# A change to a kernel

A Trainium2 kernel in raw Bass. Each change is traced through the code before it is run; then its result is given, and at the end why.

## The inputs

From the reference program:

~~~python
kernel_name = 'mk_adaln_ffn_d4_seqx_r8_ae2f1e'
~~~

The reference program's inputs, by name, type and shape:

~~~text
x: float32 [128, 32, 512]
cond_128: float32 [128, 128]
fside_S_0: float32 [32]
L0_cond_W0: float32 [128, 128]
L0_cond_b0: float32 [128]
L0_cond_W1: float32 [128, 128]
L0_cond_b1: float32 [128]
L0_cond_W2: float32 [128, 8]
L0_cond_b2: float32 [8]
L0_cond_weight: float32 [8, 32, 32, 1]
L0_cond_bias_k: float32 [8, 32]
L0_ffn_W_base: float32 [512, 512]
L0_ffn_b_base: float32 [512]
L0_ffn_W_gate: float32 [8, 512]
L0_ffn_A: float32 [8, 16, 512]
L0_ffn_B: float32 [8, 512, 16]
L1_cond_weight: float32 [32, 8, 9]
L1_cond_c_weight: float32 [32, 128]
L1_ffn_W_base: float32 [512, 512]
L1_ffn_b_base: float32 [512]
L1_ffn_W_router: float32 [8, 512]
L1_ffn_A_stack: float32 [8, 16, 512]
L1_ffn_B_stack: float32 [8, 512, 16]
L2_cond_W0: float32 [128, 128]
L2_cond_b0: float32 [128]
L2_cond_W1: float32 [128, 128]
L2_cond_b1: float32 [128]
L2_cond_W2: float32 [128, 8]
L2_cond_b2: float32 [8]
L2_cond_weight: float32 [8, 32, 32, 1]
L2_cond_bias_k: float32 [8, 32]
L2_ffn_rmsnorm_weight: float32 [512]
L2_ffn_Wg: float32 [1376, 512]
L2_ffn_Wu: float32 [1376, 512]
L2_ffn_Wd: float32 [512, 1376]
L3_cond_W0: float32 [128, 128]
L3_cond_b0: float32 [128]
L3_cond_W1: float32 [128, 128]
L3_cond_b1: float32 [128]
L3_cond_W2: float32 [128, 8]
L3_cond_b2: float32 [8]
L3_cond_weight: float32 [8, 32, 32, 1]
L3_cond_bias_k: float32 [8, 32]
L3_ffn_base_W: float32 [512, 512]
L3_ffn_base_b: float32 [512]
L3_ffn_router_W: float32 [15, 512]
L3_ffn_router_b: float32 [15]
L3_ffn_A: float32 [8, 16, 512]
L3_ffn_B: float32 [8, 512, 16]
L3_ffn_expert_map: int32 [15]
~~~

## The kernel

This version passes the check below. Parts that the changes do not touch are left out, as marked.

~~~python
import concourse.bass as bass
from concourse import mybir
from contextlib import ExitStack
P = 128
SAMPLES, CH, H = 128, 32, 512
ROWS = SAMPLES * CH
TILES = ROWS // P
SPT = P // CH
KH = H // P
EXPERTS, RANK = 8, 16
ER = EXPERTS * RANK
ROUTED = 15
INNER = 1376
ICH = 344
NCH = INNER // ICH
IK = (INNER + P - 1) // P
ILAST = INNER - (IK - 1) * P
PH = 4
NJ = H // PH
TAPS = 9
MAGIC = 12582912.0
QMAX = 127.0
NLOG = {0: EXPERTS, 1: EXPERTS, 3: ROUTED}
PADLOG = {0: 8, 1: 8, 3: 16}
NW = {l: H + ER + PADLOG[l] for l in (0, 1, 3)}
SCALING = {0: 1.0, 1: 2.0, 3: 2.0}
MLPS = (0, 2, 3)
MLPW = 2 * P + EXPERTS + 2
# ... lines 29 to 35 stand in the diff
        self.base, self.off, self.par, self.known = base, off, off % 2, known or {}
        self.at = base + off if isinstance(base, int) else self.value(1, 0)
    def value(self, mult, add):
        key = (mult, mult * self.off + add)
        if key in self.known:
            return self.known[key]
        return self.base * mult + key[1]
# ... lines 43 to 46 left out
def after(eng, sem, tile, per=1, step=None):
# ... lines 48 to 57 left out
    for sem, tile in uses:
# ... lines 59 to 62 left out
def build(nc, d):
    fp32, bf16, fp32r = mybir.dt.float32, mybir.dt.bfloat16, mybir.dt.float32r
    i32, u32 = mybir.dt.int32, mybir.dt.uint32
    ALU, ACT, AX = mybir.AluOpType, mybir.ActivationFunctionType, mybir.AxisListType
    ctx = ExitStack()
    with ctx:
        def sb(name, shape, dt=fp32):
            return ctx.enter_context(nc.sbuf_tensor(name, shape, dt))
        def sem(name):
            return ctx.enter_context(nc.semaphore(name))
        agg_dram = {l: nc.dram_tensor(f"agg{l}", (TILES, P, CH), fp32, kind="Internal").ap() for l in MLPS}
# ... lines 74 to 80 left out
        wgu = sb("wgu", [P, KH, 2 * INNER], bf16)
        wd = sb("wd", [P, IK, H], bf16)
        wgu_s = sb("wgu_s", [P, 2 * INNER])
        wd_s = sb("wd_s", [P, H])
        bias = {l: sb(f"bias{l}", [P, H]) for l in (0, 1, 3)}
# ... lines 86 to 88 left out
        ident = sb("ident", [P, P])
# ... lines 90 to 92 left out
        map_i, map_f = sb("map_i", [P, ROUTED], i32), sb("map_f", [P, ROUTED])
        member = sb("member", [P, EXPERTS, ROUTED])
        neg_half = sb("neg_half", [P, 1])
        x0, x1, x2 = ([sb(f"x{n}_{b}", [P, H]) for b in range(2)] for n in range(3))
# ... lines 97 to 111 left out
        cw = sb("cw", [P, H])
        q_t = sb("q_t", [P, KH, P], bf16)
        q2_t = sb("q2_t", [P, IK, P], bf16)
# ... lines 115 to 125 left out
        picked = sb("picked", [P, EXPERTS, ROUTED])
# ... lines 127 to 131 left out
        s1 = [sb(f"s1_{b}", [P, 1]) for b in range(2)]
        s2 = [sb(f"s2_{b}", [P, 1]) for b in range(2)]
        bias_col = {l: [sb(f"bias_col{l}_{b}", [P, 1]) for b in range(2)] for l in MLPS}
# ... lines 135 to 146 stand in the diff
        def part(width, parts=P):
            taken[0] += width
            return early[0:parts, taken[0] - width:taken[0]]
        mlp = part(3 * MLPW).rearrange("p (m n) -> p m n", m=3)
        cond_t, ctx_w, ctx_b = part(P), part(P), sb("ctx_b", [P, 1])
        mix = [part(H, EXPERTS) for _ in range(6)]
        att_t = part(3 * P, EXPERTS).rearrange("p (m n) -> p m n", m=3)
        bias_rows = part(3 * P, TILES).rearrange("p (m n) -> p m n", m=3)
        assert taken[0] <= KH * INNER
        mixb = sb("mixb", [8, 3, CH])
        b2row = sb("b2row", [P, 3, EXPERTS])
        h1, h2 = x0[1][:, 0:3 * P], xt[:, :, :, :].rearrange("p a b c -> p (a b c)")[:, 0:3 * P]
# ... lines 159 to 166 stand in the diff
        hb = bank["HB"]
# ... lines 168 to 175 stand in the diff
        in_x0 = [sem(f"in_x0_{b}") for b in range(2)]
        in_aw = {l: [sem(f"in_aw{l}_{b}") for b in range(2)] for l in MLPS}
# ... lines 178 to 188 stand in the diff
        col_ok = {l: sem(f"col_ok{l}") for l in MLPS}
        c_hi_ok, c_lo_ok, hl_mm, y_done, rt, exp_ok, hw_ok, hwt_mm, hwt_hi_ok, hwt_lo_ok, y_mm, xb_ok, x_ok = (
            {l: sem(f"{n}{l}") for l in (0, 1, 3)} for n in (
                "c_hi", "c_lo", "hl_mm", "y_done", "rt", "exp_ok", "hw_ok", "hwt_mm", "hwt_hi", "hwt_lo", "y_mm",
                "xb_ok", "x_ok"))
        t1_mm, xt_ok, t1b_mm, xp_hi_ok, xp_lo_ok, cv_mm, cz_ok, t1c_mm = (
            sem(n) for n in ("t1_mm", "xt_ok", "t1b_mm", "xp_hi", "xp_lo", "cv_mm", "cz_ok", "t1c_mm"))
        cw_ok, sq_ok, st, rms_ok, tq_mm, qt_ok = (sem(n) for n in ("cw_ok", "sq_ok", "st", "rms_ok", "tq_mm", "qt_ok"))
        am_done, rq = (sem(n) for n in ("am_done", "rq"))
        g_mm, u_mm, g_ok, silu_ok, u_ok, h_ok, am_ok = (
            sem(n) for n in ("g_mm", "u_mm", "g_ok", "silu", "u_ok", "h_ok", "am_ok"))
        st2, r2_ok, tq2_mm, q2t_ok, dn_mm, x3s_ok, x3_ok = (
            sem(n) for n in ("st2", "r2_ok", "tq2_mm", "q2t_ok", "dn_mm", "x3s_ok", "x3_ok"))
        pieces = []
        for l in (0, 1, 3):
            if l == 1:
                pieces.append((d["conv_w"].rearrange("p a n -> p (a n)"),
                               conv_hi[:, :, :].rearrange("p a n -> p (a n)"),
                               conv_lo[:, :, :].rearrange("p a n -> p (a n)"), 3 * P))
            for k in range(KH):
# ... lines 209 to 251 stand in the diff
            sp.dma_start(mlp[:, :, :], d["mlp"]).then_inc(in_mlp, 16)
            sp.dma_start(cond_t[:, :], d["cond_t"]).then_inc(in_cond, 16)
            sp.dma_start(b2row[:, :, :].rearrange("p a b -> p (a b)"),
                         d["b2"].broadcast_to((P, 3 * EXPERTS))).then_inc(in_mlp, 16)
            for n in range(6):
                sp.dma_start(mix[n], d["mix"][:, n // 2, (n % 2) * H:(n % 2 + 1) * H]).then_inc(in_mix, 16)
            sp.dma_start(mixb[:, :, :], d["mix"][:, :, AGG:AGG + CH]).then_inc(in_mix, 16)
            sp.dma_start(ctx_w, d["ctx_w"]).then_inc(in_ctx, 16)
# ... lines 260 to 290 stand in the diff
            def load_next(t):
                if t.live() and not (isinstance(t.at, int) and t.at == 0):
                    after(sp, x_ok[0], t.back(2))
                    sp.dma_start(x0[t.par][:, :], at(d["x"], t, P)).then_inc(in_x0[t.par], 16)
# ... lines 295 to 297 left out
            def store(t):
                if not t.live():
                    return
                after(sp, x_ok[3], t)
                sp.dma_start(at(d["out"], t, P), x3[t.par]).then_inc(out_stored[t.par], 16)
            def step(base, off, known=None):
# ... lines 304 to 341 stand in the diff
                known = {(1, c): sp.snap(i + c) for c in range(-5, 3)}
                known |= {(P, c * P): sp.snap(i * P + c * P) for c in (-4, -3, 1, 2)}
                step(i, 0, known)
# ... lines 345 to 347 left out
            for b in range(2):
                sp.wait_ge(out_stored[b], 16 * (TILES // 2))
        @block.gpsimd
        def _(pool):
            g = nc.gpsimd
            g.memset(ident[:, :], 0.0).then_inc(pool_const, 1)
# ... lines 354 to 411 left out
            def step(base, off):
# ... lines 413 to 423 left out
                if t3.live():
                    after(pool, x3s_ok, t3)
                    g.tensor_tensor(x3[t3.par], x3[t3.par], x2[t3.par][:, :], ALU.add).then_inc(x3_ok, 1)
                    after(pool, x3_ok, t3)
                    low(3, t3, x3[t3.par], (xs_hi[3][:, :], hi_ok[3]), (xs_lo[3][:, :], lo_ok[3]))
                kernels(2, t2.back(-1))
                x0_low(i.back(-1))
# ... lines 431 to 450 stand in the diff
                step(i, 0)
                step(i, 1)
            for i in range(LAST_LOOP, STEPS):
                step(i - i % 2, i % 2)
        @block.scalar
        def _(act):
# ... lines 457 to 464 stand in the diff
                s.activation(h1[:, m * P:(m + 1) * P], bank["X1"][:, m * P:(m + 1) * P], ACT.Gelu,
                             bias=mlp[:, m, MLPW - 2:MLPW - 1]).then_inc(net_act, 1)
            act.wait_ge(net_mm, 6)
            for m in range(3):
                s.activation(h2[:, m * P:(m + 1) * P], bank["X2"][:, m * P:(m + 1) * P], ACT.Gelu,
                             bias=mlp[:, m, MLPW - 1:MLPW]).then_inc(net_act, 1)
            act.wait_ge(att_dve, 5)
            for m in range(3):
                s.activation(atte[:, m, :], attx[:, m, :], ACT.Exp, accum_out=atts[:, m:m + 1]).then_inc(net_act, 1)
            for n in range(2):
# ... lines 475 to 483 stand in the diff
            for n in range(2, piece_end[0]):
                split_hi(n)
            def x0_high(t):
                if not t.live():
                    return
                landed(act, in_x0, t)
                after(act, cond_mm[0], t.back(1))
                s.activation(xs_hi[0][:, :], x0[t.par][:, :], ACT.Copy).then_inc(hi_ok[0], 1)
            def cond_out(l, t):
# ... lines 493 to 496 left out
                s.activation(c_full[l], bank["X2" if l == 0 else "X3"][:, :], ACT.Identity,
                             bias=bias_col[l][t.par][:, :]).then_inc(cf_ok[l], 1)
# ... lines 499 to 530 left out
            def step(base, off):
# ... lines 532 to 547 left out
                def product_out(k):
                    after(act, tq2_mm, t3, 3, k + 1)
                    after(act, dn_mm, t3.back(1))
                    src = bank["GUG"[k]]
# ... lines 552 to 563 left out
                if t3.live():
                    product_out(2)
                    s.activation(q2_t[0:ILAST, IK - 1, :], bank["G"][0:ILAST, 2 * P:3 * P], ACT.Identity,
                                 bias=-MAGIC).then_inc(q2t_ok, 1)
# ... lines 568 to 573 left out
                if t2.live():
                    after(act, cw_ok, t2)
                    after(act, u_mm, t2.back(1), NCH)
                    s.activation(q_t[:, :, :].rearrange("p a b -> p (a b)"), bank["X1"][:, :], ACT.Square,
                                 bias=bias_col[2][t2.par][:, :], accum_out=ss[:, :]).then_inc(sq_ok, 1)
# ... lines 579 to 584 left out
                if t2.live():
                    after(act, tq_mm, t2)
                    after(act, u_mm, t2.back(1), NCH)
                    s.activation(q_t[:, :, :].rearrange("p a b -> p (a b)"), bank["X1"][:, :], ACT.Identity,
                                 bias=-MAGIC).then_inc(qt_ok, 1)
                silu(0, t2)
                hwt_high(3, t4)
                if t1.live():
                    after(act, t1c_mm, t1)
                    after_last(act, (y_done[0], i), (y_done[1], t1.back(1)))
                    s.activation(c_hi[1][:, :, :].rearrange("p r (s c) -> p s r c", s=SPT),
                                 bank["X1"][:, :].rearrange("p (s r c) -> p s r c", s=SPT, r=PH),
                                 ACT.Copy).then_inc(c_hi_ok[1], 1)
                silu(1, t2)
# ... lines 599 to 647 stand in the diff
                step(i, 0)
                step(i, 1)
            for i in range(LAST_LOOP, STEPS):
                step(i - i % 2, i % 2)
        @block.vector
        def _(dve):
            v = nc.vector
# ... lines 655 to 662 stand in the diff
            dve.wait_ge(iota_ok, 2)
            v.tensor_copy(iota[:, :], iota_i[:, :]).then_inc(member_ok, 1)
            dve.wait_ge(in_map, 16)
            v.tensor_copy(map_f[:, :], map_i[:, :]).then_inc(member_ok, 1)
            dve.wait_ge(member_ok, 2)
            v.tensor_tensor(member[:, :, :], map_f[:, None, :].broadcast_to((P, EXPERTS, ROUTED)),
                            iota[:, :, None].broadcast_to((P, EXPERTS, ROUTED)), ALU.is_equal).then_inc(member_ok, 1)
            dve.wait_ge(in_mlp, 32)
            dve.wait_ge(net_mm, 9)
            lgs = bank["X3"][:, 0:3 * EXPERTS].rearrange("p (m e) -> p m e", m=3)
            v.tensor_tensor(att[:, :, :], lgs, b2row[:, :, :], ALU.add).then_inc(att_dve, 1)
            dve.wait_ge(att_dve, 1)
            v.tensor_reduce(attm[:, :], att[:, :, :], axis=AX.X, op=ALU.max).then_inc(att_dve, 1)
            dve.wait_ge(att_dve, 2)
            for m in range(3):
                v.tensor_scalar(attx[:, m, :], att[:, m, :], attm[:, m:m + 1], None,
                                ALU.subtract).then_inc(att_dve, 1)
            dve.wait_ge(net_act, 9)
            v.reciprocal(attr[:, :], atts[:, :]).then_inc(att_dve, 1)
            dve.wait_ge(att_dve, 6)
            for m in range(3):
                v.tensor_scalar(att[:, m, :], atte[:, m, :], attr[:, m:m + 1], None, ALU.mult).then_inc(att_dve, 1)
            dve.wait_ge(net_mm, 12)
            v.tensor_copy(att_t[:, :, :].rearrange("p m n -> p (m n)"), hb[0:8, 0:3 * P]).then_inc(att_dve, 1)
            for n in range(2):
# ... lines 688 to 698 stand in the diff
            v.tensor_copy(cond_bias[:, :, :].rearrange("p m t -> p (m t)"),
                          bank["X3"][:, P:P + 3 * TILES]).then_inc(c2_ok, 1)
            def bias_column(l, t):
# ... lines 702 to 704 left out
                v.tensor_copy(bias_col[l][t.par][:, :],
                              cond_bias[:, MLPS.index(l), bass.ds(t.at, 1)]).then_inc(col_ok[l], 1)
            def c_low(l, t):
# ... lines 708 to 710 left out
                v.tensor_tensor(c_lo[l][:, :, :].rearrange("p a b -> p (a b)"), bank["X2" if l == 0 else "X3"][:, :],
# ... lines 712 to 798 left out
                v.tensor_tensor(gu[:, c % 2, 0, :], bank["G"][:, 0:ICH], wgu_s[:, c * ICH:(c + 1) * ICH],
                                ALU.mult).then_inc(g_ok, 1)
                after(dve, u_mm, t, NCH, c + 1)
                v.tensor_tensor(gu[:, c % 2, 1, :], bank["U"][:, 0:ICH],
                                wgu_s[:, INNER + c * ICH:INNER + (c + 1) * ICH], ALU.mult).then_inc(u_ok, 1)
# ... lines 804 to 809 left out
            def step(base, off):
# ... lines 811 to 837 left out
                if t2.live():
# ... lines 839 to 841 left out
                    v.scalar_tensor_tensor(cw[:, :], bank["X1"][:, :], bias_col[2][t2.par][:, :], rmsw[:, :],
                                           ALU.add, ALU.mult).then_inc(cw_ok, 1)
                    after(dve, cw_ok, t2)
                    v.tensor_reduce(am[:, :], cw[:, :], axis=AX.X, op=ALU.max,
                                    apply_absolute_value=True).then_inc(am_done, 1)
# ... lines 847 to 851 left out
                    v.tensor_tensor(xp_lo[:, :, 1:1 + NJ], bank["X2"][:, :].rearrange("p (s j) -> p s j", s=SPT),
                                    xp_hi[:, :, 1:1 + NJ].bitcast(fp32), ALU.subtract).then_inc(xp_lo_ok, 1)
# ... lines 854 to 869 left out
                    v.scalar_tensor_tensor(x3[t3.par], bank["X3"][:, :], s2[t3.par][:, :], wd_s[:, :], ALU.mult,
                                           ALU.mult).then_inc(x3s_ok, 1)
# ... lines 872 to 884 left out
                if t1.live():
                    after(dve, c_hi_ok[1], t1)
                    v.tensor_tensor(c_lo[1][:, :, :].rearrange("p r (s c) -> p s r c", s=SPT),
                                    bank["X1"][:, :].rearrange("p (s r c) -> p s r c", s=SPT, r=PH),
                                    c_hi[1][:, :, :].rearrange("p r (s c) -> p s r c", s=SPT).bitcast(fp32),
                                    ALU.subtract).then_inc(c_lo_ok[1], 1)
# ... lines 891 to 893 left out
                router01_pick(1, t1)
                largest(1, t2)
                gate_up(2, t2)
# ... lines 897 to 947 stand in the diff
            with dve.Fori(FIRST_LOOP, LAST_LOOP, 2) as i:
                step(i, 0)
# ... lines 950 to 953 left out
        def _(pe):
            mm = nc.tensor.matmul
            tr = nc.tensor.transpose
            pe.wait_ge(in_mlp, 32)
            pe.wait_ge(in_cond, 16)
            for m in range(3):
                mm(bank["X1"][:, m * P:(m + 1) * P], mlp[:, m, 0:P], cond_t[:, :], start=True,
                   stop=True).then_inc(net_mm, 1)
            pe.wait_ge(in_ctx, 32)
            mm(bank["YA"][:, 0:P], ctx_w, cond_t[:, :], start=True, stop=True).then_inc(ctx_mm, 1)
            for m in range(3):
                pe.wait_ge(net_act, m + 1)
                mm(bank["X2"][:, m * P:(m + 1) * P], mlp[:, m, P:2 * P], h1[:, m * P:(m + 1) * P], start=True,
                   stop=True).then_inc(net_mm, 1)
            for m in range(3):
                pe.wait_ge(net_act, m + 4)
                mm(bank["X3"][:, m * EXPERTS:(m + 1) * EXPERTS], h2[:, m * P:(m + 1) * P],
                   mlp[:, m, 2 * P:2 * P + EXPERTS], start=True, stop=True).then_inc(net_mm, 1)
            pe.wait_ge(ident_ok, 1)
            for m in range(3):
                pe.wait_ge(att_dve, 7 + m)
                tr(bank["HB"][0:8, m * P:(m + 1) * P], att[:, m, :], ident[:, :]).then_inc(net_mm, 1)
# ... lines 976 to 985 stand in the diff
            for m in range(3):
                last = tr(bank["X3"][:, P + m * TILES:P + (m + 1) * TILES], bias_rows[:, m, :],
                          ident[0:TILES, 0:TILES])
            last.then_inc(c2_mm, 1)
            pe.wait_ge(c2_ok, 1)
            def split_done(n):
                pe.wait_ge(w_hi_ok, n)
                pe.wait_ge(w_lo_ok, n)
# ... lines 994 to 1001 left out
            def turn_cond(l, t, b):
# ... lines 1003 to 1005 left out
                for k in range(KH):
                    last = tr(bank[b][:, k * P:(k + 1) * P], c_full[l][:, k * P:(k + 1) * P], ident[:, :])
                last.then_inc(ct_mm[l], 1)
            def hidden_logits(l, t, free):
# ... lines 1010 to 1014 left out
                for k in range(KH):
                    last = mm3(hb[:, 0:NW[l] - H], c_hi[l][:, k, :], c_lo[l][:, k, :], w_hi[l][:, k, H:],
                               w_lo[l][:, k, H:], k == 0, k == KH - 1)
                last.then_inc(hl_mm[l], 1)
            def base(l, t, free, ks=range(KH)):
# ... lines 1020 to 1023 left out
                for k in ks:
                    last = mm3(ybank[l][:, :], c_hi[l][:, k, :], c_lo[l][:, k, :], w_hi[l][:, k, 0:H],
# ... lines 1026 to 1040 left out
            def turn_product(t, k):
# ... lines 1042 to 1044 left out
                dst = bank["GUG"[k]]
                if k == 2:
                    after(pe, q2t_ok, t, 4, 1)
                for c in range(4 * k, min(4 * k + 4, IK)):
                    w = P if c < IK - 1 else ILAST
                    last = tr(dst[0:w, (c % 4) * P:(c % 4 + 1) * P], hh[:, c * P:c * P + w], ident[:, :])
# ... lines 1051 to 1065 left out
            def step(base_, off):
# ... lines 1067 to 1079 left out
                if t1.live():
                    after(pe, x_ok[0], t1)
                    after_last(pe, (c_lo_ok[0], i), (cz_ok, t2))
                    rows = x1[t1.par][:, :].rearrange("p (j q) -> p q j", q=PH)
                    for q in range(PH):
                        last = tr(bank["X2"][:, q * P:(q + 1) * P], rows[:, q, :], ident[:, :])
# ... lines 1086 to 1088 left out
                if t1.live():
                    after(pe, xt_ok, t1)
                    for s in range(SPT):
                        last = tr(bank["X2"][:, s * NJ:(s + 1) * NJ],
# ... lines 1093 to 1096 left out
                if t3.live():
                    after(pe, q2t_ok, t3, 4)
                    after_last(pe, (c_lo_ok[3], t4), (x3s_ok, t3.back(1)))
                    for c in range(IK):
                        w = P if c < IK - 1 else ILAST
                        last = mm(bank["X3"][:, :], q2_t[0:w, c, :], wd[0:w, c, :], start=(c == 0),
# ... lines 1103 to 1106 left out
                if t1.live():
# ... lines 1108 to 1110 left out
                    for n in range(3):
                        last = mm3(out, conv_hi[:, n, :], conv_lo[:, n, :], xp_hi[:, :, n:n + NJ],
                                   xp_lo[:, :, n:n + NJ], n == 0, n == 2)
                    last.then_inc(cv_mm, 1)
                if t2.live():
                    after(pe, rq, t2)
                    for k in range(KH):
                        last = tr(bank["X1"][:, k * P:(k + 1) * P], cw[:, k * P:(k + 1) * P], ident[:, :])
# ... lines 1119 to 1122 left out
                if t1.live():
                    after(pe, cz_ok, t1)
                    after_last(pe, (qt_ok, t2), (c_lo_ok[1], t2))
                    for s in range(SPT):
                        last = tr(bank["X1"][:, s * P:(s + 1) * P], cz[:, s * NJ:(s + 1) * NJ], ident[:, :])
                    last.then_inc(t1c_mm, 1)
                base(3, t4, [], rear)
                gate_up(1, t2)
                lora(3, t4)
                hidden_logits(1, t1, [(hwt_lo_ok[3], t4), (hwt_lo_ok[0], i), (hwt_lo_ok[1], t2)])
# ... lines 1133 to 1160 stand in the diff
            for i in range(4, FIRST_LOOP):
                step(i - i % 2, i % 2)
            with pe.Fori(FIRST_LOOP, LAST_LOOP, 2) as i:
# ... lines 1164 to 1167 left out
def kernel(**inputs):
# ... lines 1169 to 1194 left out
    mix = np.stack([np.concatenate([a[f"L{l}_cond_weight"][..., 0].transpose(0, 2, 1).reshape(EXPERTS, AGG),
# ... lines 1196 to 1230 left out
~~~

## The check

Each version is built for the chip and then run in the instruction-level simulator with its race detector on. The run must end, and the outputs must be finite and agree with the reference within bounds. A version can fail by a data race, a semaphore race, a deadlock, NaN or inf, wrong values, a read of memory that it has not written, or a refusal by the build. The simulator fills memory that was never written with NaN and refuses most reads of bytes that still belong to an earlier tile.

## Change 1, to the kernel above

~~~diff
--- before.py
+++ after.py
@@ -29,7 +29,11 @@
 AGG = CH * CH
 FIRST_LOOP, LAST_LOOP = 6, 30
 STEPS = TILES + 4
-GUK = 22
+GUK = (2 * INNER + P - 1) // P
+GU_LAST = 2 * INNER - (GUK - 1) * P
+UNITS = GUK + KH
+QSLOTS = 5
+WSLOTS = 3
 RT, RT3 = 10, 11
 class Tile:
     def __init__(self, base, off, known=None):
@@ -135,12 +139,22 @@
         s1q = [sb(f"s1q_{b}", [P, 1]) for b in range(2)]
         am4, am2, s2r, s2inv = sb("am4", [P, NCH]), sb("am2", [P, 1]), sb("s2r", [P, 1]), sb("s2inv", [P, 1])
         gu = sb("gu", [P, 2, 2, ICH])
-        wslot = [gu[:, b].rearrange("p a n -> p (a n)") for b in range(2)]
+        gu_flat = gu[:, :, :, :].rearrange("p b a n -> p (b a n)")
+        wslot = [gu_flat[:, b * 2 * ICH:(b + 1) * 2 * ICH] for b in range(2)]
+        wslot = [gu_flat[:, b * 2 * ICH:(b + 1) * 2 * ICH] for b in range(2)]
+        wslot.append(q2_t[:, :, :].rearrange("p k n -> p (k n)").bitcast(fp32))
         late = sb("late", [P, INNER + 3 * H])
         hh = late[:, 0:INNER]
         x3 = [late[:, INNER + b * H:INNER + (b + 1) * H] for b in range(2)]
         c3_full = late[:, INNER + 2 * H:INNER + 3 * H]
-        qslot = [late[:, b * INNER:(b + 1) * INNER] for b in range(2)]
+        def unit_slot(u):
+            if u < GUK:
+                b = u % QSLOTS
+                return late[:, b * H:(b + 1) * H], b
+            b = QSLOTS - 2 if (u - GUK) % 2 == 0 else 0
+            return late[:, b * H:b * H + INNER], b
+        mixed = [[late[:, (2 * m + h) * H:(2 * m + h + 1) * H] for h in range(2)] for m in range(2)]
+        mixed.append([late[:, 4 * H:5 * H], x2[0][:, :]])
         c_full = {0: c0_full[:, :], 3: c3_full}
         early = wgu[:, :, :].rearrange("p k n -> p (k n)").bitcast(fp32)
         taken = [0]
@@ -159,8 +173,8 @@
         att, attx, atte = sb("att", [P, 3, EXPERTS]), sb("attx", [P, 3, EXPERTS]), sb("atte", [P, 3, EXPERTS])
         attm, atts, attr = sb("attm", [P, 3]), sb("atts", [P, 3]), sb("attr", [P, 3])
         aggb_sb = sb("aggb_sb", [P, 3, CH])
-        wam, winv = [sb(f"wam{b}", [P, 2]) for b in range(2)], [sb(f"winv{b}", [P, 2]) for b in range(2)]
-        wscale, wscale_t = sb("wscale", [P, GUK + KH]), cw[0:GUK + KH, 0:P]
+        wam, winv, wscale = (sb(n, [P, UNITS]) for n in ("wam", "winv", "wscale"))
+        wscale_t = cw[0:UNITS, 0:P]
         bank = {n: ctx.enter_context(nc.psum_tensor(n, [P, H], fp32))
                 for n in ("X1", "X2", "X3", "G", "U", "HB", "YA", "YB")}
         ybank = {0: bank["YA"], 1: bank["YB"], 3: bank["YA"]}
@@ -168,8 +182,8 @@
         HT = 256
         in_mlp, in_cond, in_ctx, in_mix, in_rows, in_map, in_c2 = (
             sem(n) for n in ("in_mlp", "in_cond", "in_ctx", "in_mix", "in_rows", "in_map", "in_c2"))
-        in_w = [sem(f"in_w{b}") for b in range(2)]
-        in_q = [sem(f"in_q{b}") for b in range(2)]
+        in_w = [sem(f"in_w{b}") for b in range(WSLOTS)]
+        in_q = [sem(f"in_q{b}") for b in range(QSLOTS)]
         in_scales = sem("in_scales")
         agg_out = [sem(f"agg_out{l}") for l in MLPS]
         scales_out, scales_mm, scales_ok = sem("scales_out"), sem("scales_mm"), sem("scales_ok")
@@ -178,11 +192,12 @@
         out_stored = [sem(f"out_stored{b}") for b in range(2)]
         pool_const, ident_ok, blocks_ok, iota_ok, member_ok, pads_ok = (
             sem(n) for n in ("pool_const", "ident_ok", "blocks_ok", "iota_ok", "member_ok", "pads_ok"))
-        net_mm, net_act, att_dve, mix_mm, mix_ev, ctx_mm, ctx_ok, c2_mm, c2_ok = (
-            sem(n) for n in ("net_mm", "net_act", "att_dve", "mix_mm", "mix_ev", "ctx_mm", "ctx_ok", "c2_mm", "c2_ok"))
+        net_mm, net_act, att_dve, mix_mm, ctx_mm, ctx_ok, c2_mm, c2_ok = (
+            sem(n) for n in ("net_mm", "net_act", "att_dve", "mix_mm", "ctx_mm", "ctx_ok", "c2_mm", "c2_ok"))
+        mix_ev = [sem(f"mix_ev{l}") for l in MLPS]
         w_hi_ok, w_lo_ok = sem("w_hi_ok"), sem("w_lo_ok")
-        q_am, q_s, q_max, q_scaled, q_clip, q_mm, q_ev = (
-            sem(n) for n in ("q_am", "q_s", "q_max", "q_scaled", "q_clip", "q_mm", "q_ev"))
+        q_am, q_s, q_max, q_mm, q_ev = (sem(n) for n in ("q_am", "q_s", "q_max", "q_mm", "q_ev"))
+        q_scaled = [sem(n) for n in ("q_scaled_act", "q_scaled_dve")]
         hi_ok, lo_ok, bd_full, bd_hi_ok, bd_lo_ok, cond_mm = (
             {l: sem(f"{n}{l}") for l in MLPS} for n in ("xs_hi", "xs_lo", "bd_full", "bd_hi", "bd_lo", "cond_mm"))
         cf_ok, ct_mm = ({l: sem(f"{n}{l}") for l in (0, 3)} for n in ("cf_ok", "ct_mm"))
@@ -209,43 +224,29 @@
                 pieces.append((d[f"w{l}"][:, k, :], w_hi[l][:, k, :], w_lo[l][:, k, :], NW[l]))
             pieces.append((d[f"b{l}"], b_hi[l][:, :], b_lo[l][:, :], H))
         piece_end = {0: 5, 1: 11, 3: 16}
-        quants = []
-        for j in range(11):
-            n = min(2, 22 - 2 * j)
-            quants.append(("gu", j, n))
-        for j in range(KH):
-            quants.append(("d", j, 1))
-        GU_LAST = 2 * INNER - 21 * P
-        def q_banks(item):
-            kind, j, n = quants[item]
-            out = []
-            if kind == "gu":
-                for a in range(n):
-                    c = 2 * j + a
-                    rows = P if c < 21 else GU_LAST
-                    out.append(([(rows, a * H + k * P, P) for k in range(KH)], ("gu", c, rows)))
-            else:
-                for g in range(3):
-                    ks = range(4 * g, min(4 * g + 4, IK))
-                    out.append(([(P, k * P, P if k < IK - 1 else ILAST) for k in ks], ("d", j, g)))
+        def unit_rows(u):
+            return GU_LAST if u == GUK - 1 else P
+        def unit_turns(u):
+            if u < GUK:
+                return [([(k * P, P) for k in range(KH)], wgu[:, :, u * P:u * P + unit_rows(u)])]
+            j, out = u - GUK, []
+            for g in range(0, IK, 4):
+                ks = range(g, min(g + 4, IK))
+                full = sum(k < IK - 1 for k in ks)
+                out.append(([(k * P, P if k < IK - 1 else ILAST) for k in ks],
+                            wd[:, g:g + full, j * P:(j + 1) * P]))
             return out
-        q_first = []
-        nb = 0
-        for it in range(len(quants)):
-            q_first.append(nb)
-            nb += len(q_banks(it))
-        q_total = nb
+        def unit_load(u):
+            return 16 * sum(unit_slot(v)[1] == unit_slot(u)[1] for v in range(u + 1))
+        turns_before = [0]
+        for u in range(UNITS):
+            turns_before.append(turns_before[-1] + len(unit_turns(u)))
+        QBANKS = ("G", "U", "X3")
+        MIXBANKS = (("G", "U"), ("X1", "X2"), ("HB", "X3"))
         def mm3(out, lh, ll, rh, rl, start, stop, **kw):
             nc.tensor.matmul(out, lh, rh, start=start, stop=False, **kw)
             nc.tensor.matmul(out, lh, rl, start=False, stop=False, **kw)
             return nc.tensor.matmul(out, ll, rh, start=False, stop=stop, **kw)
-        def clip_ranges(it):
-            kind, j, n = quants[it]
-            if kind == "d":
-                return [(P, 0, INNER)]
-            if 2 * j + n == 22:
-                return [(P, 0, H), (GU_LAST, H, 2 * H)]
-            return [(P, 0, n * H)]
         block = ctx.enter_context(nc.Block())
         @block.sync
         def _(sp):
@@ -260,31 +261,32 @@
             sp.dma_start(ctx_b[:, :], d["ctx_b"]).then_inc(in_ctx, 16)
             def piece(n):
                 src, _, _, w = pieces[n]
-                if n >= 2:
-                    sp.wait_ge(w_hi_ok, n - 1)
-                    sp.wait_ge(w_lo_ok, n - 1)
-                sp.dma_start(wslot[n % 2][:, 0:w], src).then_inc(in_w[n % 2], 16)
-            for n in range(2):
+                if n >= WSLOTS:
+                    sp.wait_ge(w_hi_ok, n - WSLOTS + 1)
+                    sp.wait_ge(w_lo_ok, n - WSLOTS + 1)
+                sp.dma_start(wslot[n % WSLOTS][:, 0:w], src).then_inc(in_w[n % WSLOTS], 16)
+            sp.dma_start(map_i[:, :], d["expert_map"].broadcast_to((P, ROUTED))).then_inc(in_map, 16)
+            for n in range(WSLOTS):
                 piece(n)
+            sp.dma_start(x0[0][:, :], d["x"][0:P]).then_inc(in_x0[0], 16)
             for r, (name, dst) in enumerate((("bias0", bias[0]), ("bias1", bias[1]), ("bias3", bias[3]),
                                              ("rmsw", rmsw))):
                 sp.dma_start(dst[:, :], d[name].broadcast_to((P, H))).then_inc(in_rows, 16)
             sp.dma_start(router_b[:, :], d["router_b"].broadcast_to((P, ROUTED))).then_inc(in_rows, 16)
-            sp.dma_start(map_i[:, :], d["expert_map"].broadcast_to((P, ROUTED))).then_inc(in_map, 16)
-            sp.dma_start(x0[0][:, :], d["x"][0:P]).then_inc(in_x0[0], 16)
             for m, l in enumerate(MLPS):
-                sp.wait_ge(mix_ev, 3 * m + 3)
-                sp.dma_start(agg_dram[l].rearrange("t (s i) o -> (t s) (i o)", s=SPT),
-                             qslot[m % 2][:, 0:AGG]).then_inc(agg_out[m], 16)
+                sp.wait_ge(mix_ev[m], 3)
+                for h in range(2):
+                    sp.dma_start(agg_dram[l].rearrange("t (s i) o -> (t s) (i o)", s=SPT)[:, h * H:(h + 1) * H],
+                                 mixed[m][h]).then_inc(agg_out[m], 16)
                 sp.dma_start(aggb_dram[l].rearrange("t (s o) -> (t s) o", s=SPT),
                              aggb_sb[:, m, :]).then_inc(agg_out[m], 16)
-            for n in range(2, piece_end[0]):
+            for n in range(WSLOTS, piece_end[0]):
                 piece(n)
             def params(l, t):
                 if not t.live():
                     return
                 k = MLPS.index(l)
-                sp.wait_ge(agg_out[k], 32)
+                sp.wait_ge(agg_out[k], 48)
                 after(sp, bd_full[l], t.back(2))
                 sp.dma_start(aw[l][t.par][:, :], at(agg_dram[l], t).rearrange("t p o -> (t p) o")).then_inc(
                     in_aw[l][t.par], 16)
@@ -304,38 +306,35 @@
                 i = Tile(base, off, known)
                 load_next(i.back(-1))
                 store(i.back(4))
-            def quant_loads():
-                for it, (kind, j, n) in enumerate(quants):
-                    if it < 2:
-                        for m in range(3):
-                            sp.wait_ge(agg_out[m], 32)
-                    else:
-                        sp.wait_ge(q_mm, q_first[it - 1])
-                    s = qslot[it % 2]
-                    if kind == "d":
-                        sp.dma_start(s[:, :], d["wd"][j * P:(j + 1) * P, :]).then_inc(in_q[it % 2], 16)
-                        continue
-                    for a in range(n):
-                        c = 2 * j + a
-                        rows = P if c < 21 else GU_LAST
-                        sp.dma_start(s[0:rows, a * H:(a + 1) * H],
-                                     d["wgu"][c * P:c * P + rows, :]).then_inc(in_q[it % 2], 16)
+            def unit(u):
+                dst, b = unit_slot(u)
+                if u < QSLOTS:
+                    for m in range(3):
+                        sp.wait_ge(agg_out[m], 48)
+                else:
+                    last = u - QSLOTS if u < GUK else u - 3 if u == GUK else u - 2
+                    sp.wait_ge(q_mm, turns_before[last + 1])
+                src = d["wgu"][u * P:u * P + unit_rows(u), :] if u < GUK else d["wd"][(u - GUK) * P:][0:P, :]
+                sp.dma_start(dst[0:unit_rows(u), :], src).then_inc(in_q[b], 16)
             for m, l in enumerate(MLPS):
-                sp.wait_ge(agg_out[m], 32)
+                sp.wait_ge(agg_out[m], 48)
                 sp.dma_start(bias_rows[:, m, :], aggb_dram[l]).then_inc(in_c2, 16)
             load_next(Tile(0, 0))
             step(0, 0)
             for n in range(piece_end[0], piece_end[1]):
                 piece(n)
+            for n in range(piece_end[1], piece_end[1] + WSLOTS):
+                piece(n)
             step(0, 1)
-            quant_loads()
+            for n in range(piece_end[1] + WSLOTS, piece_end[3]):
+                piece(n)
+            for u in range(UNITS):
+                unit(u)
             sp.wait_ge(scales_ok, 2)
             sp.dma_start(scales_dram.rearrange("a (c p) -> (a c) p", p=P), wscale_t).then_inc(scales_out, 16)
             sp.wait_ge(scales_out, 16)
             sp.dma_start(wgu_s[:, :], scales_dram[:, 0:2 * INNER].broadcast_to((P, 2 * INNER))).then_inc(in_scales, 16)
             sp.dma_start(wd_s[:, :], scales_dram[:, GUK * P:].broadcast_to((P, H))).then_inc(in_scales, 16)
-            for n in range(piece_end[1], piece_end[3]):
-                piece(n)
             for i in range(2, FIRST_LOOP):
                 step(i - i % 2, i % 2)
             with sp.Fori(FIRST_LOOP, LAST_LOOP, 2) as i:
@@ -431,20 +430,11 @@
                 gated(0, t2)
                 gated(1, t2)
                 gated(2, t2)
-            def quant_clip():
-                for it, (kind, j, n) in enumerate(quants):
-                    pool.wait_ge(q_scaled, 2 * (it + 1))
-                    rng = clip_ranges(it)
-                    for r, a, b in rng:
-                        v = qslot[it % 2][0:r, a:b]
-                        ins = g.tensor_scalar(v, v, MAGIC + QMAX, MAGIC - QMAX, ALU.min, ALU.max)
-                        ins.then_inc(q_clip, 2 // len(rng))
             pool.wait_ge(in_rows, 16 * 5)
             kernels(0, Tile(0, 0))
             x0_low(Tile(0, 0))
             step(0, 0)
             step(0, 1)
-            quant_clip()
             for i in range(2, FIRST_LOOP):
                 step(i - i % 2, i % 2)
             with pool.Fori(FIRST_LOOP, LAST_LOOP, 2) as i:
@@ -457,8 +447,8 @@
             s = nc.scalar
             def split_hi(n):
                 _, hi, _, w = pieces[n]
-                act.wait_ge(in_w[n % 2], 16 * (n // 2 + 1))
-                s.activation(hi, wslot[n % 2][:, 0:w], ACT.Copy).then_inc(w_hi_ok, 1)
+                act.wait_ge(in_w[n % WSLOTS], 16 * (n // WSLOTS + 1))
+                s.activation(hi, wslot[n % WSLOTS][:, 0:w], ACT.Copy).then_inc(w_hi_ok, 1)
             act.wait_ge(in_mlp, 32)
             act.wait_ge(net_mm, 3)
             for m in range(3):
@@ -475,9 +465,7 @@
                 split_hi(n)
             for m in range(3):
                 act.wait_ge(mix_mm, 3 * m + 1)
-                if m == 2:
-                    act.wait_ge(agg_out[0], 32)
-                s.activation(qslot[m % 2][:, 0:H], bank["G"][:, :], ACT.Copy).then_inc(mix_ev, 1)
+                s.activation(mixed[m][0], bank[MIXBANKS[m][0]][:, :], ACT.Copy).then_inc(mix_ev[m], 1)
             act.wait_ge(ctx_mm, 1)
             act.wait_ge(in_ctx, 32)
             s.activation(conv_bias[:, :], bank["YA"][:, 0:P], ACT.Identity, bias=ctx_b[:, :]).then_inc(ctx_ok, 1)
@@ -599,49 +587,39 @@
                 exps(1, t1)
                 silu(2, t2)
                 silu(3, t2)
-            def quant_act():
-                for it, (kind, j, n) in enumerate(quants):
-                    act.wait_ge(q_max, 2 * (it + 1))
-                    for a in range(2):
-                        if kind == "d":
-                            v = qslot[it % 2][:, a * (INNER // 2):(a + 1) * (INNER // 2)]
-                            sc = winv[it % 2][:, 0:1]
-                        else:
-                            rows = P if 2 * j + a < 21 else GU_LAST
-                            v = qslot[it % 2][0:rows, a * H:(a + 1) * H]
-                            sc = winv[it % 2][0:rows, a:a + 1]
-                        s.activation(v, v, ACT.Identity, scale=sc, bias=MAGIC).then_inc(q_scaled, 1)
-                    if it >= 1:
-                        quant_evac(it - 1)
-                quant_evac(len(quants) - 1)
-            def quant_evac(it):
-                for k, (_, target) in enumerate(q_banks(it)):
-                    n = q_first[it] + k
+            def unit_evac(u):
+                for k, (_, dst) in enumerate(unit_turns(u)):
+                    n = turns_before[u] + k
                     act.wait_ge(q_mm, n + 1)
-                    src = bank["GU"[n % 2]]
-                    if target[0] == "gu":
-                        _, c, rows = target
-                        s.activation(wgu[:, :, c * P:c * P + rows],
-                                     src[:, :].rearrange("p (k i) -> p k i", k=KH)[:, :, 0:rows], ACT.Identity,
-                                     bias=-MAGIC).then_inc(q_ev, 1)
-                    else:
-                        _, j, g3 = target
-                        w = 4 if g3 < 2 else 2
-                        ins = s.activation(wd[:, 4 * g3:4 * g3 + w, j * P:(j + 1) * P],
-                                           src[:, 0:w * P].rearrange("p (k i) -> p k i", k=w), ACT.Identity,
-                                           bias=-MAGIC)
-                        if g3 == 2:
-                            ins = s.activation(wd[0:ILAST, IK - 1, j * P:(j + 1) * P],
-                                               src[0:ILAST, 2 * P:3 * P], ACT.Identity, bias=-MAGIC)
-                        ins.then_inc(q_ev, 1)
+                    src = bank[QBANKS[n % 3]]
+                    full, rows = dst.shape[1], dst.shape[2]
+                    ins = s.activation(dst, src[:, 0:full * P].rearrange("p (k i) -> p k i", k=full)[:, :, 0:rows],
+                                       ACT.Identity, bias=-MAGIC)
+                    if u >= GUK and full < 3:
+                        ins = s.activation(wd[0:ILAST, IK - 1, (u - GUK) * P:(u - GUK + 1) * P],
+                                           src[0:ILAST, full * P:(full + 1) * P], ACT.Identity, bias=-MAGIC)
+                    ins.then_inc(q_ev, 1)
+            def quantise():
+                for u in range(0, UNITS, 2):
+                    if u > GUK:
+                        unit_evac(u - 2)
+                        unit_evac(u - 1)
+                    act.wait_ge(q_max, u // 2 + 1)
+                    v = unit_slot(u)[0]
+                    s.activation(v, v, ACT.Identity, scale=winv[:, u:u + 1], bias=MAGIC).then_inc(q_scaled[0], 1)
+                    if 0 < u <= GUK:
+                        unit_evac(u - 2)
+                        unit_evac(u - 1)
+                unit_evac(UNITS - 2)
+                unit_evac(UNITS - 1)
             x0_high(Tile(0, 0))
             step(0, 0)
             for n in range(piece_end[0], piece_end[1]):
                 split_hi(n)
             step(0, 1)
-            quant_act()
             for n in range(piece_end[1], piece_end[3]):
                 split_hi(n)
+            quantise()
             for i in range(2, FIRST_LOOP):
                 step(i - i % 2, i % 2)
             with act.Fori(FIRST_LOOP, LAST_LOOP, 2) as i:
@@ -655,8 +633,8 @@
             def split_lo(n):
                 _, hi, lo, w = pieces[n]
                 dve.wait_ge(w_hi_ok, n + 1)
-                v.tensor_tensor(lo, wslot[n % 2][:, 0:w], hi.bitcast(fp32), ALU.subtract).then_inc(w_lo_ok, 1)
-            v.memset(wscale[:, :], 1.0).then_inc(q_s, 1)
+                v.tensor_tensor(lo, wslot[n % WSLOTS][:, 0:w], hi.bitcast(fp32), ALU.subtract).then_inc(w_lo_ok, 1)
+            v.memset(wam[:, :], 1.0).then_inc(q_am, 1)
             for x in (xp_hi, xp_lo):
                 for j in (0, NJ + 1):
                     v.memset(x[:, :, j:j + 1].bitcast(fp32), 0.0).then_inc(pads_ok, 1)
@@ -688,11 +666,9 @@
                 split_lo(n)
             for m in range(3):
                 dve.wait_ge(mix_mm, 3 * m + 2)
-                if m == 2:
-                    dve.wait_ge(agg_out[0], 32)
-                v.tensor_copy(qslot[m % 2][:, H:2 * H], bank["U"][:, :]).then_inc(mix_ev, 1)
+                v.tensor_copy(mixed[m][1], bank[MIXBANKS[m][1]][:, :]).then_inc(mix_ev[m], 1)
                 dve.wait_ge(mix_mm, 3 * m + 3)
-                v.tensor_copy(aggb_sb[:, m, :], bank["YB"][:, m * P:m * P + CH]).then_inc(mix_ev, 1)
+                v.tensor_copy(aggb_sb[:, m, :], bank["YB"][:, m * P:m * P + CH]).then_inc(mix_ev[m], 1)
             for n in range(2, piece_end[0]):
                 split_lo(n)
             dve.wait_ge(c2_mm, 1)
@@ -897,51 +873,36 @@
                 router01_weigh(1, t1)
                 largest(2, t2)
                 gate_up(3, t2)
-            q_am_count, q_load_count, n_am, n_ld = [], [], 0, [0, 0]
-            for it, (kind, j, n) in enumerate(quants):
-                n_am += 2 if kind == "gu" and 2 * j + n == 22 else 1
-                n_ld[it % 2] += 16 * n
-                q_am_count.append(n_am)
-                q_load_count.append(n_ld[it % 2])
-            def quant_max():
-                for it, (kind, j, n) in enumerate(quants):
-                    b = it % 2
-                    dve.wait_ge(in_q[b], q_load_count[it])
-                    dve.wait_ge(q_scaled, max(2 * (it - 1), 0)) if it >= 2 else None
-                    if kind == "d":
-                        v.tensor_reduce(wam[b][:, 0:1], qslot[b][:, :], axis=AX.X, op=ALU.max,
+            def quantise():
+                def scaled(u):
+                    x = unit_slot(u)[0][0:unit_rows(u), :]
+                    v.tensor_scalar(x, x, winv[0:unit_rows(u), u:u + 1], MAGIC, ALU.mult,
+                                    ALU.add).then_inc(q_scaled[1], 1)
+                for u in range(0, UNITS, 2):
+                    for w in (u, u + 1):
+                        x, b = unit_slot(w)
+                        dve.wait_ge(in_q[b], unit_load(w))
+                        dve.wait_ge(q_am, 1)
+                        v.tensor_reduce(wam[0:unit_rows(w), w:w + 1], x[0:unit_rows(w), :], axis=AX.X, op=ALU.max,
                                         apply_absolute_value=True).then_inc(q_am, 1)
-                        dve.wait_ge(q_am, q_am_count[it])
-                        dst, rng = wscale[:, GUK + j:GUK + j + 1], [(P, 0, 1)]
-                    else:
-                        if 2 * j + n == 22:
-                            rng = [(P, 0, 1), (GU_LAST, 1, 2)]
-                        else:
-                            rng = [(P, 0, n)]
-                        for r, a0, a1 in rng:
-                            v.tensor_reduce(wam[b][0:r, a0:a1],
-                                            qslot[b][0:r, a0 * H:a1 * H].rearrange("p (a n) -> p a n", a=a1 - a0),
-                                            axis=AX.X, op=ALU.max, apply_absolute_value=True).then_inc(q_am, 1)
-                        dve.wait_ge(q_am, q_am_count[it])
-                        dst = wscale[:, 2 * j:2 * j + n]
-                    dve.wait_ge(q_s, 1)
-                    for k, (r, a0, a1) in enumerate(rng):
-                        v.tensor_scalar(dst[0:r, a0:a1], wam[b][0:r, a0:a1], 1.0 / QMAX, 1e-8, ALU.mult,
-                                        ALU.max).then_inc(q_s, 1)
-                    dve.wait_ge(q_s, 1 + q_am_count[it])
-                    for k, (r, a0, a1) in enumerate(rng):
-                        v.reciprocal(winv[b][0:r, a0:a1], dst[0:r, a0:a1]).then_inc(q_max, 2 // len(rng))
+                    dve.wait_ge(q_am, u + 3)
+                    v.tensor_scalar(wscale[:, u:u + 2], wam[:, u:u + 2], 1.0 / QMAX, 1e-8, ALU.mult,
+                                    ALU.max).then_inc(q_s, 1)
+                    dve.wait_ge(q_s, u // 2 + 1)
+                    v.reciprocal(winv[:, u:u + 2], wscale[:, u:u + 2]).then_inc(q_max, 1)
+                    dve.wait_ge(q_max, u // 2 + 1)
+                    scaled(u + 1)
             dve.wait_ge(c2_ok, 1)
             bias_column(0, Tile(0, 0))
             step(0, 0)
             for n in range(piece_end[0], piece_end[1]):
                 split_lo(n)
             step(0, 1)
-            quant_max()
-            dve.wait_ge(scales_mm, 1)
-            v.tensor_copy(wscale_t, bank["X3"][0:GUK + KH, 256:256 + P]).then_inc(scales_ok, 2)
             for n in range(piece_end[1], piece_end[3]):
                 split_lo(n)
+            quantise()
+            dve.wait_ge(scales_mm, 1)
+            v.tensor_copy(wscale_t, bank["X2"][0:UNITS, 0:P]).then_inc(scales_ok, 2)
             dve.wait_ge(in_scales, 32)
             for i in range(2, FIRST_LOOP):
                 step(i - i % 2, i % 2)
@@ -976,10 +937,11 @@
             pe.wait_ge(in_mix, 16 * 7)
             for m in range(3):
                 pe.wait_ge(att_dve, 10)
+                for h in range(2):
+                    mm(bank[MIXBANKS[m][h]][:, :], att_t[:, m, :], mix[2 * m + h], start=True,
+                       stop=True).then_inc(mix_mm, 1)
                 if m:
-                    pe.wait_ge(mix_ev, 3 * m)
-                mm(bank["G"][:, :], att_t[:, m, :], mix[2 * m], start=True, stop=True).then_inc(mix_mm, 1)
-                mm(bank["U"][:, :], att_t[:, m, :], mix[2 * m + 1], start=True, stop=True).then_inc(mix_mm, 1)
+                    pe.wait_ge(mix_ev[m - 1], 3)
                 mm(bank["YB"][:, m * P:m * P + CH], att_t[:, m, :], mixb[:, m, :], start=True,
                    stop=True).then_inc(mix_mm, 1)
             pe.wait_ge(in_c2, 48)
@@ -1133,28 +1095,29 @@
                 gate_up(2, t2)
                 base(1, t1, [(x_ok[1], t2)], front)
                 gate_up(3, t2)
-            def quant_turn():
-                for it in range(len(quants)):
-                    pe.wait_ge(q_clip, 2 * (it + 1))
-                    for k, (parts, _) in enumerate(q_banks(it)):
-                        n = q_first[it] + k
-                        if n >= 2:
-                            pe.wait_ge(q_ev, n - 1)
-                        for a, (rows, col, w) in enumerate(parts):
-                            last = tr(bank["GU"[n % 2]][0:w, a * P:a * P + rows], qslot[it % 2][0:rows, col:col + w],
+            def quantise():
+                for u in range(UNITS):
+                    pe.wait_ge(q_scaled[u % 2], u // 2 + 1)
+                    rows, x = unit_rows(u), unit_slot(u)[0]
+                    for k, (parts, _) in enumerate(unit_turns(u)):
+                        n = turns_before[u] + k
+                        if n >= 3:
+                            pe.wait_ge(q_ev, n - 2)
+                        for a, (col, w) in enumerate(parts):
+                            last = tr(bank[QBANKS[n % 3]][0:w, a * P:a * P + rows], x[0:rows, col:col + w],
                                       ident[0:rows, 0:rows])
                         last.then_inc(q_mm, 1)
-                pe.wait_ge(q_max, 2 * len(quants))
-                tr(bank["X3"][0:GUK + KH, 256:256 + P], wscale[:, :], ident[:, :]).then_inc(scales_mm, 1)
+                pe.wait_ge(q_max, UNITS // 2)
+                tr(bank["X2"][0:UNITS, 0:P], wscale[:, :], ident[:, :]).then_inc(scales_mm, 1)
                 pe.wait_ge(scales_ok, 2)
-                pe.wait_ge(q_ev, q_total)
+                pe.wait_ge(q_ev, turns_before[UNITS])
             split_done(piece_end[0])
             pe.wait_ge(ctx_ok, 1)
             step(0, 0)
             split_done(piece_end[1])
             pe.wait_ge(pads_ok, 4)
             step(0, 1)
-            quant_turn()
+            quantise()
             for i in range(2, 4):
                 step(0 + i - i % 2, i % 2)
             split_done(piece_end[3])
~~~

### Trace

1. The diff in order.
 - Constants: GUK = (2752+127)//128 = 22, GU_LAST = 2752-2688 = 64, UNITS = 26, QSLOTS 5, WSLOTS 3.
 - `wslot`: two halves of `gu` plus `q2_t` bitcast to fp32. `qslot` becomes `unit_slot` over `late`; `mixed` uses `late` and `x2[0]`.
 - `wam`, `winv`, `wscale` become [P, 26]; `wscale_t` is cw[0:26].
 - Semaphores: in_w x3, in_q x5, mix_ev x3, q_scaled x2; q_clip goes.
 - Sync: piece waits, map/x0 loads moved, agg stores split, agg_out 48, unit loads last.
 - Pool: quant_clip removed. Act, DVE, PE: `quantise`, moved after the piece splits. Mixing uses MIXBANKS.

2. Shapes. `late` is 1376+1536 = 2912 fp32. Slots b*512 for b=0..4 end at 2560. The wd slots are 3*512 = 1536 to 2912 and 0 to 1376: disjoint and inside. `mixed[1]` uses 1024..2048 and `mixed[2][0]` 2048..2560. `wslot[2]`: q2_t is [P, 11, 128] bf16 = 1408 bf16 = 704 fp32; `gu` halves are 688. NW is 512+128+8 = 648 or 656. All fit. The duplicated `wslot = [...]` line is harmless. Space: wam/winv/wscale grow by less than 200 bytes; no sum needed.

3. Piece pipeline. Pieces: layer 0 five, layer 1 six, layer 3 five, ending 5, 11, 16. Piece n waits `w_hi_ok >= n-2` and `w_lo_ok >= n-2`, so piece n-3 is split. In-slot wait: 16*(n//3+1). One DMA at a time per slot sem, since the next load waits for the split that waited for the former. Good.
 The sync order: pieces 0-2, 3-4, step(0,0), 5..10, then 11..13, then step(0,1), then 14, 15. Piece 11 waits w_hi_ok >= 9, i.e. pieces 0..8 split; act does 5..10 after its step(0,0). Piece 13 waits 11: piece 10 split, done before step(0,1) on act. No dependence on sync's step(0,1), so no cycle there. DVE order is the same.

4. Does `gu` or `q2_t` get used by step(0,0)/step(0,1) while pieces 11..13 sit in them? In step(0,1), i is tile 1, t1 tile 0; gate_up is on t2, which is not live until step 2, and q2_t writes are on t3. Not live. The splits finish in program order on act and DVE before step 2. First q2_t writer is act's own product_out; a DVE read of wslot[2] by split_lo against an act write for tile 0 at step 3 comes long after chains through u_mm. In unit-wise terms, PE also waits `split_done(piece_end[3])` at i=4. The DVE split precedes its quantise, whose results act awaits. Closed.

5. `late` reuse: c3_full is late 2400..2912, x3 and hh at t2 or later; none before step 2. xs for layer 3 likewise. `x2[0]` as `mixed[2][1]`: after the mixing, x2[0] for tile 0 in the passing code is first written by layer 1's output. Who orders the agg DMA read of x2[0] before that write? Unit loads wait agg_out, but step(0,1) precedes them. Layer-1 x2 is made from router 1 results, themselves after tile 0's x_ok[0] from layer 0 conditioning, which needs `params(0, ..)`: that waits only `agg_out[0] >= 48`. agg_out[2] is not in that wait. But sync issues in order: `params`' DMA for tile 0 inside load_next/step, after the loop `sp.wait_ge(agg_out[m], 48)` for all m with the bias_rows DMA. `load_next(Tile(0, 0))` follows that loop. So aw[0] for tile 0 is loaded only after all three agg_out reach 48, and everything downstream follows it.

6. agg_out is 3 DMAs per m: 2 halves plus aggb = 48. agg_dram view [.., h*512:(h+1)*512], AGG = 1024. `mix_ev[m]` gets act 1, DVE 2 = 3. Good: the wait is full completion.

7. Mixing banks. m=0 G,U; m=1 X1,X2; m=2 HB,X3. The prior contents: X1 holds net layer 1 outputs, read by act into h1 (net_act 3); X2 read into h2 (net_act 6). X3 logits read by DVE at att_dve 1. HB transposes read by DVE copy, `att_dve` tenth. PE waits `att_dve >= 10`: increments are add 1, reduce 2, three subtracts 5, reciprocal 6, three mult 9, copy 10. Copy waits net_mm 12. att_dve 10 implies the act stages 3 and 6 finished, since logits need h2. Does att_t's own read need it? Same wait. Then is X3 overwritten by the bias_rows transposes `X3[:, P:P+96]` while DVE reads mixed[2][1] from X3? PE waits `in_c2 >= 48`, which follows agg_out all 48, following mix_ev[2] 3. Closed. X2/HB are next used in step(0,0) and X1 in step(0,1), after c2. G and U first used by gate_up or quantise, after.
 YB: mm for m waits mix_ev[m-1] 3. Columns m*128 in the same bank; DVE read of m-1 is closed by mix_ev. The order on PE: two mms, then the wait, then YB. YA ctx: act reads YA later for conv_bias, while YB is another bank. mix_mm counts: per m first +1, second +2, third +3: act waits 3m+1, DVE 3m+2, 3m+3. PE completes in order per the Trainium skill's tensor engine page. Act copying G while PE writes U: other banks.

8. h1 lies in x0[1], h2 in xt. x0[0] load moved earlier: unaffected. mixed into `late`: mixed[0] 0..1024 written after mix_mm; late has no earlier user. 

9. Early aliasing: `early` is `wgu` as fp32, holding mlp, cond_t, ctx_w, mix, att_t and bias_rows. Unit evac writes wgu after c2; readers long done on PE before step(0,0). The bias_rows transposes precede. Fine.

10. Quantise DVE. u=0: `unit_load(0)` = 16, unit 1 on slot 1 = 16. `q_am >= 1` from the memset of all [P, 26]. The reduce writes columns w; q_am after u=0: 3 = u+3. u=2: 5. Right. Partial unit 21: rows 64, wam rows 64.. stay 1.0. scalar, reciprocal: q_s u//2+1, q_max u//2+1. DVE scaled(u+1) rows-limited. Act scales the even unit with all rows; even units 20 and 22.. are full. Range: MAGIC + x*winv, no clip. absmax*1/(absmax/127) can be 127(1±eps), rounded to 127: clip is a no-op. In-place activation Identity with immediate bias MAGIC: one fma with single rounding; DVE mult then add fp32 rounds product first: ties differ negligibly, as the reference does likewise.

11. Loads: for u in 5..21, waits q_mm turns_before[u-4], i.e. unit u-5's transposes done. That is the same slot. u=22: slot 3 start 1536..2912 overlaps slots 3, 4; last users: units with u%5==3: 18; 4: 19. `last = u-3` = 19. Good. u=23: slot 0..1376 covers slots 0,1,2: units 20, 21 on 0, 1, and 17 on 2; last = u-2 = 21. u=24: last 22; u=25: 23. Good. unit_slot 22 b=3: loads counted: slot 3 units 3,8,13,18,22 = 80, 24 = 96. Slot 0: 0,5,10,15,20,23 = 96, 25 = 112. Region of slot 4 within b=3: no confusion.
 Does in_q have one DMA in flight per sem? Yes, by q_mm waits.

12. PE: q_scaled[u%2] >= u//2+1. Turns: gu one each, 22; wd three each (IK = 11: 4,4,3), 34 total. Bank QBANKS[n%3], n>=3 waits q_ev n-2: evac n-3. Good. Unit 21 rows 64: transposes [128, 64] at a*128; evac src[:, 0:512] rearranged k=4, [:, :, 0:64]. `dst` wgu[:, :, 2688:2752]. full = dst.shape[1] = KH 4, rows = 64. For wd: dst wd[:, g:g+full, 128]; g=8 full = ks 8,9 = 2 (<3), tail rows ILAST = 1376-1280 = 96, columns 256:384. Good. First sub-ACT reads src; the last carries q_ev; ScalarE is strict FIFO, though the earlier may lack an increment, matching the two-in-one idiom.

13. Act/PE/DVE cycle. Act u=0: scale; u=2: scale, evac 0, 1; ...; u=22: `0<u<=GUK`, scale 22, evac 20, 21. Does unit 22 load need evac? It needs q_mm through unit 19 (turns 20), which needs q_ev 17 (evac 0..16); act at u=20 evacuates 18, 19. But at act's u=22 q_max 12 needs units 22 and 23 loaded; 23 needs q_mm turns_before[22] = 22, unit 21's transpose n=21, waiting q_ev >= 19: evac 18, done. PE 20 waits q_ev 18. So closed. u=24: act evacs 22, 23 first; needs q_mm up to 28; PE n=22..27 with evacs progressing; unit 23 scaled by DVE at u=22. Good. Units 24, 25 loads need units 22, 23 turned: q_mm 28, needs q_ev >= 25, supplied. Middle u=6: units 5,6,7 loads need units 0,1,2 transposed; n=2 no wait, unit 3 needs evac 0. At act u=6, evacs 0..3 done; unit 7 needs unit 2 turned: fine.

14. Scales: X2[0:26, 0:128] transposed from wscale. Is X2 free after step(0,1)? X2 in step 1: x1 transposes for tile 0, xp split and cond for tile 1 (c0 in X2, read by act and DVE c_low). PE in its own step waited `c_lo_ok[0], i` before writing x1 transposes; then a second set with readers xp_hi, xp_lo; then the convolution `out`, whose bank is elided, with cz_ok awaited by PE before the X1 transpose. The xp reads precede cv_mm, hence ordered. The DVE copy of X2 into cw: cw is first used at t2 in step 2; the DMA read of wscale_t is ended by in_scales 32 on DVE. The next X2 PE write waits scales_ok 2.
 QBANKS X3 and G, U during quantise: X3 in step(0,1): cond for t4 or the `wd` matmuls for t3, not live. bias_rows copy read done (c2_ok). Fine.
 Does `q2_t` or layer-3 pieces need more? PE's 4-step split_done(16) stands.

15. Does sync deadlock around params in later steps? `unit` loads precede step 2 loads; act and PE quantise also precede step 2. load_next in step(0,1) prefetches tile 2 x0 waiting `x_ok[0]` of tile 0, reached in step(0,0)/(0,1) by the engines, needing pieces 5..10 only if step(0,1) does; these are issued earlier. Pieces 14, 15 then wait on splits after step(0,1): act and DVE reach it. The prefetched kernels in the pool for layer 2 need aw via earlier params.

16. Closing. x0[1] holds h1, and load_next(tile 1) overwrites it only after the agg_out loop. The in-place scaling of units on two engines touches disjoint slots. The riskiest new access is `mixed[2][1]` in x2[0], closed by `sp.wait_ge(agg_out[m], 48)` before `load_next(Tile(0, 0))`. The forecast is a pass, with remaining doubt over elided step lines.

Verdict before the run: it passes the check (chance of passing: 77 in 100).

### Result

The version passed the check.

## Why change 1 passed

A near version failed with a semaphore race:

~~~text
SemaphoreRace: Activation (I-1029) increments semaphore 142:mix_ev from 3 to 4 and is not ordered after SP (I-75)'s wait for it >= 3, which can be met by DVE (I-1982) (incremented it to 2), DVE (I-1984) (incremented it to 3) and also by DVE (I-1982) (incremented it to 2) and this update: on hardware the wait may pass after either.
~~~

From that version to this one (the hunks that bear on the fault; 5 others are left out):

~~~diff
--- before.py
+++ after.py
@@ -193,6 +193,7 @@
         pool_const, ident_ok, blocks_ok, iota_ok, member_ok, pads_ok = (
             sem(n) for n in ("pool_const", "ident_ok", "blocks_ok", "iota_ok", "member_ok", "pads_ok"))
-        net_mm, net_act, att_dve, mix_mm, mix_ev, ctx_mm, ctx_ok, c2_mm, c2_ok = (
-            sem(n) for n in ("net_mm", "net_act", "att_dve", "mix_mm", "mix_ev", "ctx_mm", "ctx_ok", "c2_mm", "c2_ok"))
+        net_mm, net_act, att_dve, mix_mm, ctx_mm, ctx_ok, c2_mm, c2_ok = (
+            sem(n) for n in ("net_mm", "net_act", "att_dve", "mix_mm", "ctx_mm", "ctx_ok", "c2_mm", "c2_ok"))
+        mix_ev = [sem(f"mix_ev{l}") for l in MLPS]
         w_hi_ok, w_lo_ok = sem("w_hi_ok"), sem("w_lo_ok")
         q_am, q_s, q_max, q_mm, q_ev = (sem(n) for n in ("q_am", "q_s", "q_max", "q_mm", "q_ev"))
@@ -274,5 +275,5 @@
             sp.dma_start(router_b[:, :], d["router_b"].broadcast_to((P, ROUTED))).then_inc(in_rows, 16)
             for m, l in enumerate(MLPS):
-                sp.wait_ge(mix_ev, 3 * m + 3)
+                sp.wait_ge(mix_ev[m], 3)
                 for h in range(2):
                     sp.dma_start(agg_dram[l].rearrange("t (s i) o -> (t s) (i o)", s=SPT)[:, h * H:(h + 1) * H],
@@ -463,5 +466,5 @@
             for m in range(3):
                 act.wait_ge(mix_mm, 3 * m + 1)
-                s.activation(mixed[m][0], bank[MIXBANKS[m][0]][:, :], ACT.Copy).then_inc(mix_ev, 1)
+                s.activation(mixed[m][0], bank[MIXBANKS[m][0]][:, :], ACT.Copy).then_inc(mix_ev[m], 1)
             act.wait_ge(ctx_mm, 1)
             act.wait_ge(in_ctx, 32)
@@ -661,7 +667,7 @@
             for m in range(3):
                 dve.wait_ge(mix_mm, 3 * m + 2)
-                v.tensor_copy(mixed[m][1], bank[MIXBANKS[m][1]][:, :]).then_inc(mix_ev, 1)
+                v.tensor_copy(mixed[m][1], bank[MIXBANKS[m][1]][:, :]).then_inc(mix_ev[m], 1)
                 dve.wait_ge(mix_mm, 3 * m + 3)
-                v.tensor_copy(aggb_sb[:, m, :], bank["YB"][:, m * P:m * P + CH]).then_inc(mix_ev, 1)
+                v.tensor_copy(aggb_sb[:, m, :], bank["YB"][:, m * P:m * P + CH]).then_inc(mix_ev[m], 1)
             for n in range(2, piece_end[0]):
                 split_lo(n)
@@ -936,5 +942,5 @@
                        stop=True).then_inc(mix_mm, 1)
                 if m:
-                    pe.wait_ge(mix_ev, 3 * m)
+                    pe.wait_ge(mix_ev[m - 1], 3)
                 mm(bank["YB"][:, m * P:m * P + CH], att_t[:, m, :], mixb[:, m, :], start=True,
                    stop=True).then_inc(mix_mm, 1)
~~~

The place most easily broken is the evacuation of the mixing results. The change gives each mix its own pair of banks for its two wide products. PE's wait on `mix_ev`, which stood ahead of the `bank["G"]` matmul for m = 1 and 2, moves behind both wide matmuls, ahead of the `bank["YB"]` matmul. ScalarE's copy for the next mix is therefore no longer held back until the previous mix has been evacuated: its `act.wait_ge(mix_mm, 3 * m + 1)` needs only PE's next matmul.

In the near version all mixes shared one `mix_ev`. Its message shows SP's wait for 3 met either by DVE's increments to 2 and 3, or by DVE's to 2 plus an Activation increment. That increment is likely ScalarE's copy for m = 1, overtaking DVE's `aggb_sb` copy for m = 0. SP could then store `aggb_sb` before DVE had written it.

The passing lines are `mix_ev = [sem(f"mix_ev{l}") for l in MLPS]` and `sp.wait_ge(mix_ev[m], 3)`. Each counter receives exactly three increments, one from ScalarE and two from DVE, so 3 can only mean all three. PE's `pe.wait_ge(mix_ev[m - 1], 3)` is exact too. The rule, that a wait must not be satisfiable by different sets of increments, comes from the message. The earlier passing kernel also shared one counter, but its PE wait for `3 * m` before the next `bank["G"]` matmul kept ScalarE from running ahead.

On a chip. No chip run of this version is shown, and a pass in the simulator leaves that open.

The trace in hindsight. The forecast was right. Step 6 decided it: `mix_ev[m]` gets one ScalarE and two DVE increments, so a wait for 3 is complete. It did not ask what a shared counter would have allowed, and step 16 named `x2[0]` as the riskiest access instead, so the real risk is closed but not recognised. Step 1 is wrong in two harmless details: `wscale` was already [P, 26] before the change, and PE's `quantise()` was not moved, since it still runs before `split_done(piece_end[3])`. Step 10's claim about the reference's rounding is a guess. Step 5 relies on left-out lines for where `params` is called and `x2[0]` is written, and step 14 on left-out lines for the users of X2 and X3. The pass settles these doubts for the simulator's check only.

To carry over. When a change removes the wait that kept one engine from running ahead, check every counter that several engines increment: a wait on it must be reachable only by the intended set, as a counter per mix ensured here.
